# A change to a kernel

A Trainium2 kernel in raw Bass. Each change is traced through the code before it is run; then its result is given, and at the end why.

## The inputs

From the reference program:

~~~python
kernel_name = 'mk_adaln_d1_jaxref_r8_0cb672'
_drawn_inputs = setup_inputs
def setup_inputs(seed: int=0):
    np.random.seed(seed)
    _w = jnp.asarray
    def _L0_attn_setup():
        import jax, jax.numpy as jnp
        import numpy as np
        HEADS = 8
        BLOCK = 32
        key = jax.random.key(seed)
        ks = jax.random.split(key, 4)
        b, n, d, f = (4, 512, 128, 128)
        x = jax.random.normal(ks[0], (b, n, d), dtype=jnp.float32)
        w_qkv = jax.random.normal(ks[1], (3 * d, d), dtype=jnp.float32) * d ** (-0.5)
        w_out = jax.random.normal(ks[2], (d, d), dtype=jnp.float32) * d ** (-0.5)
        b_out = jnp.zeros((d,), dtype=jnp.float32)
        proj = jax.random.normal(ks[3], (HEADS, d // HEADS, f), dtype=jnp.float32) * (d // HEADS) ** (-0.5)
        return {'x': x, 'w_qkv': w_qkv, 'w_out': w_out, 'b_out': b_out, 'proj': proj}
    _L0_attn_in = _L0_attn_setup()
    def _L0_ffn_setup():
        import jax, jax.numpy as jnp
        import numpy as np
        E, D, F, GATE_DIM = (8, 128, 512, 16)
        B, T = (2, 256)
        key = jax.random.key(seed)
        ks = jax.random.split(key, 7)
        s = 0.02
        return {'hidden_states': jax.random.normal(ks[0], (B, T, D), dtype=jnp.float32), 'w_red': jax.random.normal(ks[1], (D, GATE_DIM), dtype=jnp.float32) * s, 'wg': jax.random.normal(ks[2], (E, GATE_DIM), dtype=jnp.float32), 'w1': jax.random.normal(ks[3], (E, D, F), dtype=jnp.float32) * s, 'b1': jax.random.normal(ks[4], (E, F), dtype=jnp.float32) * s, 'w2': jax.random.normal(ks[5], (E, F, D), dtype=jnp.float32) * s, 'b2': jax.random.normal(ks[6], (E, D), dtype=jnp.float32) * s}
    _L0_ffn_in = _L0_ffn_setup()
    _L0_c = _w((lambda *s: np.random.randn(*s).astype(np.float32) * 0.05)(4, 128))
    _L0_wmod = _w((lambda *s: np.random.randn(*s).astype(np.float32) * 0.05)(128, 6 * 128) * 128 ** (-0.5))
    _d = {'L0_attn_x': _L0_attn_in['x'], 'L0_attn_w_qkv': _L0_attn_in['w_qkv'], 'L0_attn_w_out': _L0_attn_in['w_out'], 'L0_attn_b_out': _L0_attn_in['b_out'], 'L0_attn_proj': _L0_attn_in['proj'], 'L0_ffn_w_red': _L0_ffn_in['w_red'], 'L0_ffn_wg': _L0_ffn_in['wg'], 'L0_ffn_w1': _L0_ffn_in['w1'], 'L0_ffn_b1': _L0_ffn_in['b1'], 'L0_ffn_w2': _L0_ffn_in['w2'], 'L0_ffn_b2': _L0_ffn_in['b2'], 'L0_c': _L0_c, 'L0_wmod': _L0_wmod}
    _x0 = _d['L0_attn_x']
    _d['L0_attn_x'] = jax.random.normal(jax.random.fold_in(jax.random.key(seed), 1), (4, 1024, 128), dtype=_x0.dtype)
    del _x0
    return _d
def setup_inputs(seed=0):
    import zlib
    import numpy as np
    out = dict(_drawn_inputs(seed))
    spreads = {'L0_attn_b_out': (0.0, 0.341)}
    factors = {'L0_attn_proj': 8.0,
     'L0_ffn_w_red': 8.0,
     'L0_ffn_wg': 8.0,
     'L0_ffn_w1': 8.0,
     'L0_ffn_b1': 8.0,
     'L0_ffn_w2': 8.0,
     'L0_ffn_b2': 23.641}
    for name, (base, spread) in spreads.items():
        noise = np.random.default_rng([zlib.crc32(name.encode()), seed]).standard_normal(out[name].shape)
        drawn = base * np.exp(spread * noise) if base else spread * noise
        out[name] = jnp.asarray(drawn.astype(out[name].dtype))
    for name, factor in factors.items():
        out[name] = (out[name] * factor).astype(out[name].dtype)
    return out
~~~

## The kernel

This version passes the check below. Parts that the changes do not touch are left out, as marked.

~~~python
from contextlib import ExitStack
import concourse.bass as bass
from concourse import mybir
P = 128
ALU = mybir.AluOpType
ACT = mybir.ActivationFunctionType
AX = mybir.AxisListType
F32 = mybir.dt.float32
F32R = mybir.dt.float32r
BF16 = mybir.dt.bfloat16
I32 = mybir.dt.int32
EPS = 1e-5
def adaln_kernel(nc, x, w_qkv, w_out, b_out, proj, w_red, wg, w1, b1_t, w2, b2, c_cols, wmod, out):
    B, N, D = x.shape
# ... lines 15 to 17 left out
    T = B * N
    NT = T // P
    TG = 4
    GT = TG * P
    NG = T // GT
    GB_ = N // GT
    BLK = 32
    NC = P // BLK
    VW = HD + 1
    HH = H // 2
    FC = F // P
# ... lines 29 to 34 stand in the diff
    BODY = HEAD + (SLOTS - 1 - HEAD) // RING * RING
    R = 3 * D + 1
    assert D == P and FEAT == P and H * HD == P and HH == NC and 2 * HD == BLK
    xf = x.rearrange("b n d -> (b n) d")
    of = out.rearrange("b n d -> (b n) d")
    sorted_rows = nc.dram_tensor("sorted_rows", [DUMMY + P, R], F32, kind="Internal").ap()
    ctx = ExitStack()
    with ctx:
        def sb(name, shape, dt=F32):
            return ctx.enter_context(nc.sbuf_tensor(name, shape, dt))
        def sem(name):
            return ctx.enter_context(nc.semaphore(name))
        x_all = sb("x_all", [P, NT, D])
# ... lines 48 to 55 left out
        wo_g = sb("wo_g", [P, B, P])
        bout_bc = sb("bout_bc", [P, D])
        wmod_sb = sb("wmod_sb", [P, 6 * D])
        cT = sb("cT", [P, B])
        ecT = sb("ecT", [P, B])
        siluT = sb("siluT", [P, B])
# ... lines 62 to 69 stand in the diff
        wg_sq = sb("wg_sq", [E, GD])
        wg_n = sb("wg_n", [E, 4])
        wg_u = sb("wg_u", [E, GD])
        wgT = sb("wgT", [GD, E])
        w_gate = sb("w_gate", [P, E])
# ... lines 75 to 78 left out
        before = sb("before", [P, P], BF16)
# ... lines 80 to 82 left out
        ids = sb("ids", [P, NT])
        pad_rec = sb("pad_rec", [P, R])
# ... lines 85 to 97 left out
        phi = sb("phi", [P, 4, 2, GT])
        a_sb = sb("a_sb", [P, 2, HH, TG, BLK])
        vbd = sb("vbd", [P, TG, H, NC, VW])
        den = sb("den", [P, TG * NC])
        rden = sb("rden", [P, TG * NC])
# ... lines 103 to 114 stand in the diff
        lge = sb("lge", [P, TG, E])
        lgs = sb("lgs", [P, TG])
        score = sb("score", [P, TG])
        cand = sb("cand", [P, TG, E])
        cmax = sb("cmax", [P, TG])
        pick = sb("pick", [P, TG, E], BF16)
        carry = sb("carry", [P, E])
# ... lines 122 to 138 stand in the diff
        endt = sb("endt", [P, 2, E])
        skip = sb("skip", [P, E])
        past = sb("past", [P, SLOTS, E])
        hop = sb("hop", [P, SLOTS, E])
        expf = sb("expf", [P, 2, SLOTS])
        rowf = sb("rowf", [P, 2, SLOTS])
        region0 = sb("region0", [P, E])
        tiles128 = sb("tiles128", [P, NT])
        slot_no = sb("slot_no", [P, SLOTS])
        exp_i = sb("exp_i", [P, SLOTS], I32)
        row_i = sb("row_i", [P, SLOTS], I32)
        carry_i = sb("carry_i", [P, E], I32)
        rin = sb("rin", [P, RING, R])
# ... lines 152 to 158 left out
        tok = sb("tok", [P, RING], I32)
# ... lines 160 to 166 left out
        l_attn = sem("l_attn"); l_mod = sem("l_mod"); l_c = sem("l_c"); l_gate = sem("l_gate"); l_x0 = sem("l_x0"); l_x = sem("l_x")
        l_exp = sem("l_exp")
        c_pool = sem("c_pool"); c_dve = sem("c_dve"); c_mix = sem("c_mix"); c_exp = sem("c_exp"); set_silu = sem("set_silu")
        p_mix = sem("p_mix"); p_cols = sem("p_cols"); p_wv = sem("p_wv"); p_rows = sem("p_rows"); p_turn = sem("p_turn"); p_gate = sem("p_gate")
        set_khi = sem("set_khi"); set_mix = sem("set_mix"); set_cols = sem("set_cols"); set_wv = sem("set_wv"); set_rows = sem("set_rows")
        set_mod = sem("set_mod"); c_mod = sem("c_mod"); set_turn = sem("set_turn"); set_gate = sem("set_gate"); set_wg = sem("set_wg")
        set_perm = sem("set_perm"); c_wg = sem("c_wg"); c_wgr = sem("c_wgr"); set_wog = sem("set_wog"); set_bout = sem("set_bout")
# ... lines 174 to 184 stand in the diff
        f_out = [sem(f"f_out{b}") for b in range(RING)]
        block = ctx.enter_context(nc.Block())
        def pad_region(eng, e):
            row = eng.value_load(carry_i[0:1, e:e + 1], min_val=e * REGION, max_val=e * REGION + T)
            eng.dma_start(sorted_rows[bass.ds(row, P), :], pad_rec[:, :]).then_inc(s_tail, 16)
        @block.sync
        def _(sp):
            sp.dma_start(wqkv_sb[:, :, :], w_qkv.rearrange("(j r) d -> r j d", j=3)).then_inc(l_attn, 16)
            sp.dma_start(proj_bd[:, 0, :], proj.rearrange("h k f -> (h k) f")).then_inc(l_attn, 16)
            xt = xf.rearrange("(t p) d -> p t d", p=P)
            sp.dma_start(x_all[:, 0:TG, :], xt[:, 0:TG, :]).then_inc(l_x0, 16)
            sp.dma_start(cT[:, :], c_cols).then_inc(l_c, 16)
            sp.dma_start(wmod_sb[:, :], wmod).then_inc(l_mod, 16)
            sp.dma_start(wo_sb[:, :], w_out).then_inc(l_gate, 16)
            sp.dma_start(bout_bc[:, :], b_out.rearrange("(a d) -> a d", a=1).partition_broadcast(P)).then_inc(l_gate, 16)
            sp.dma_start(wred_sb[:, :], w_red).then_inc(l_gate, 16)
            sp.dma_start(wg_sb[:, :], wg).then_inc(l_gate, 16)
            sp.dma_start(x_all[:, TG:NT, :], xt[:, TG:NT, :]).then_inc(l_x, 16)
            by_expert = w1b2[:, :].rearrange("p (e f) -> p e f", e=E)
            sp.dma_start(by_expert[:, :, 0:F], w1.rearrange("e d f -> d e f")).then_inc(l_exp, 16)
            sp.dma_start(w2_sb[:, :].rearrange("p (e c d) -> p e c d", e=E, c=FC),
                         w2.rearrange("e (c p) d -> p e c d", p=P)).then_inc(l_exp, 16)
            sp.dma_start(b1_cols[:, :], b1_t).then_inc(l_exp, 16)
# ... lines 208 to 223 stand in the diff
            sp.wait_ge(s_table, 2)
            first_rows = [sp.value_load(row_i[0:1, s:s + 1], min_val=0, max_val=DUMMY) for s in range(RING)]
            sp.wait_ge(s_tail, 16 * (E + 1))
            sp.wait_ge(s_scat, 16 * NT)
            def load_slot(s, b):
                row = sp.value_load(row_i[0:1, bass.ds(s, 1)], min_val=0, max_val=DUMMY)
                sp.dma_start(rin[:, b, :], sorted_rows[bass.ds(row, P), :]).then_inc(f_in[b], 16)
            def reload_slot(s, b):
                sp.wait_ge(f_yd, s - RING + 1)
                load_slot(s, b)
            for s, row in enumerate(first_rows):
                sp.dma_start(rin[:, s, :], sorted_rows[bass.ds(row, P), :]).then_inc(f_in[s], 16)
            with sp.Fori(RING, WHOLE - RING + 1, RING) as s:
# ... lines 237 to 241 left out
        def _(pool):
            g_ = nc.gpsimd
            g_.memset(ident[:, :], 0.0).then_inc(c_pool, 1)
            g_.memset(ones_b[:, :], 1.0).then_inc(c_pool, 1)
            g_.memset(blk_mask[:, :, :], 1.0).then_inc(c_pool, 1)
            g_.memset(neg_half[:, :], -0.5)
            g_.iota(tiles128[:, :], [[P, NT]], base=0, channel_multiplier=0, allow_small_or_imprecise_dtypes=True)
            g_.iota(region0[:, :], [[REGION, E]], base=0, channel_multiplier=0, allow_small_or_imprecise_dtypes=True)
            g_.iota(slot_no[:, :], [[1, SLOTS]], base=0, channel_multiplier=0, allow_small_or_imprecise_dtypes=True)
            g_.iota(rev[:, :], [[-1, E]], base=E, channel_multiplier=0, allow_small_or_imprecise_dtypes=True)
            g_.iota(ids[:, :], [[P, NT]], base=0, channel_multiplier=1,
                    allow_small_or_imprecise_dtypes=True).then_inc(c_pool, 1)
            pool.wait_ge(c_pool, 4)
            g_.affine_select(out=ident[:, :], in_=ident[:, :], compare_op=ALU.not_equal, fill=1.0,
                             base=0, pattern=[[-1, P]], channel_multiplier=1).then_inc(c_pool, 1)
            g_.affine_select(out=before[:, :], in_=ones_b[:, :], compare_op=ALU.is_gt, fill=0.0,
                             base=0, pattern=[[1, P]], channel_multiplier=-1).then_inc(c_pool, 1)
            g_.affine_select(out=blk_mask[:, :, :], in_=blk_mask[:, :, :], compare_op=ALU.is_ge, fill=0.0,
                             base=0, pattern=[[-BLK, NC], [0, VW]], channel_multiplier=1).then_inc(c_pool, 1)
            pool.wait_ge(c_pool, 7)
            g_.affine_select(out=blk_mask[:, :, :], in_=blk_mask[:, :, :], compare_op=ALU.is_ge, fill=0.0,
                             base=BLK - 1, pattern=[[BLK, NC], [0, VW]], channel_multiplier=-1).then_inc(c_pool, 1)
            pool.wait_ge(l_attn, 32)
            g_.affine_select(out=proj_bd[:, 1:H, :], in_=proj_bd[:, 0:1, :].broadcast_to([P, H - 1, FEAT]),
# ... lines 266 to 268 left out
            g_.affine_select(out=proj_bd[:, :, :], in_=proj_bd[:, :, :], compare_op=ALU.is_ge, fill=0.0,
                             base=HD - 1, pattern=[[HD, H], [0, FEAT]], channel_multiplier=-1).then_inc(c_pool, 1)
            def rsqrt(out, in_, done):
                n = in_.shape[0]
                g_.tensor_tensor(out, in_, neg_half[0:n, 0:in_.shape[1]], ALU.pow).then_inc(done, 1)
            def norm1_apply(g):
                pool.wait_ge(l_x, 16)
                pool.wait_ge(s_ln1, 3 * g + 3)
                rsqrt(ln1_rs[:, :], ln1_ve[:, :], s_rs1)
                g_.tensor_tensor(xc[:, :, :], x_all[:, bass.ds(g * TG, TG), :], ln1_mv[:, :, 0:1].broadcast_to([P, TG, D]),
                                 ALU.subtract).then_inc(s_xc, 1)
                pool.wait_ge(s_rs1, g + 1)
                pool.wait_ge(s_xc, g)
                pool.wait_ge(s_xt, g)
                g_.tensor_tensor(xn[:, :, :], xc[:, :, :], ln1_rs[:, :].unsqueeze(2).broadcast_to([P, TG, D]),
                                 ALU.mult).then_inc(s_xn, 1)
            pool.wait_ge(s_ln1, 3)
            rsqrt(ln1_rs[:, :], ln1_ve[:, :], s_rs1)
            def setup_rows():
                pool.wait_ge(set_mod, 1)
                pool.wait_ge(set_turn, 1)
                g_.tensor_tensor(wo_g[:, :, :], woT[:, :].unsqueeze(1).broadcast_to([P, B, P]), mod_bc[:, :, 0, :],
# ... lines 291 to 293 left out
                g_.tensor_tensor(mod_bc[:, :, 0, :], mod_bc[:, :, 0, :],
                                 bout_bc[:, :].unsqueeze(1).broadcast_to([P, B, D]), ALU.mult).then_inc(set_bout, 1)
            def wait_then(s, value):
                pool.wait_ge(s, value)
                pool.sem_inc(seq_pool, 1)
            def residual_base(g, first):
# ... lines 300 to 304 left out
                g_.tensor_tensor(xb[:, :, :], x_all[:, bass.ds(g * TG, TG), :],
                                 mod_bc[:, bass.ds(g // GB_, 1), 0, :].broadcast_to([P, TG, D]), ALU.add).then_inc(s_xb, 1)
            def split_lo(g):
                pool.wait_ge(s_hi, g + 1)
                g_.tensor_tensor(hT_lo[:, bass.ds(g % 2, 1), :].rearrange("p a n -> p (a n)"), hT[:, :],
                                 hT_hi[:, bass.ds(g % 2, 1), :].rearrange("p a n -> p (a n)").bitcast(F32), ALU.subtract).then_inc(s_lo, 1)
            def norm2_scale(g, first):
                pool.wait_ge(s_rs2, g + 1)
                pool.wait_ge(s_nh, g + 1)
                g_.tensor_tensor(h2[:, :, :], h2[:, :, :], ln2_rs[:, :].unsqueeze(2).broadcast_to([P, TG, D]), ALU.mult).then_inc(s_nm, 1)
# ... lines 315 to 360 stand in the diff
                    build_scale(g - 2, firstp2)
                if prev:
                    pool.wait_ge(s_ln2, 3 * g)
                    rsqrt(ln2_rs[:, :], ln2_ve[:, :], s_rs2)
            split_lo(0)
# ... lines 366 to 373 stand in the diff
            residual_base(NG - 1, False)
            scatter(NG - 3)
            pool.wait_ge(s_ln2, 3 * NG)
            rsqrt(ln2_rs[:, :], ln2_ve[:, :], s_rs2)
            build_scale(NG - 2, False)
            scatter(NG - 2)
            build_scale(NG - 1, False)
            scatter(NG - 1)
            def put(s, b):
                wait_then(f_yd, s + 1)
                g_.indirect_dma_start(out=of[:, :], out_offset=bass.IndirectOffsetOnAxis(ap=tok[:, b:b + 1], axis=0),
                                      in_=yo[:, b, :], in_offset=None, bounds_check=T - 1,
                                      oob_is_err=False).then_inc(f_out[b], 16)
            with pool.Fori(0, WHOLE - RING + 1, RING) as s:
# ... lines 388 to 394 left out
        def _(act):
# ... lines 396 to 400 left out
            def exp_head(g, h, between):
                act.wait_ge(s_x, 2 * (H * g + h + 1))
                if not (isinstance(g, int) and g == 0 and h < 2):
                    act.wait_ge(s_phi, 2 * (H * g + h - 1))
                nc.scalar.activation(ebuf[:, h % 2, :, :], x_ps[h % 2], ACT.Relu, scale=-1.0).then_inc(s_neg, 1)
                between()
                act.wait_ge(s_neg, H * g + h + 1)
# ... lines 408 to 414 left out
            def keep_hT(g, first):
# ... lines 416 to 418 left out
                else:
                    act.wait_ge(s_v, g)
                    act.wait_ge(s_lo, g)
                nc.scalar.activation(hT[:, :], t_ps, ACT.Identity, bias=modT[:, 0, bass.ds(g, 1)],
                                     scale=modT[:, 1, bass.ds(g, 1)]).then_inc(s_ht, 1)
            def keep_v(g, first):
# ... lines 425 to 427 left out
                nc.scalar.copy(vals[:, :, :, :].rearrange("p t h d -> p (t h d)"), t_ps).then_inc(s_vs, 1)
            def keep_h2T(g):
                act.wait_ge(s_h2t, g + 1)
                nc.scalar.copy(h2T[:, :, :].rearrange("p t d -> p (t d)"), t_ps if is_last(g) else m_ps).then_inc(s_h2ts, 1)
            def keep_logits(g):
                act.wait_ge(s_lg, g + 1)
                if not (isinstance(g, int) and g == 0):
                    act.wait_ge(s_lgd, g)
                nc.scalar.copy(lg_sb[:, :, :].rearrange("p t e -> p (t e)"), (ps[:, 6, :] if is_last(g) else m_ps)[:, 0:TG * E]).then_inc(s_lgs, 1)
# ... lines 437 to 439 left out
            def step(g, now, prev, prev2, nxt, first=False, first2=False):
                for h in range(H):
                    def older():
                        if h < 2 and prev:
                            keep_a(g - 1, h + 6, first2)
                        if h >= 2 and now:
                            keep_a(g, h - 2, first)
                    if h == 3 and prev2:
                        keep_h2T(g - 2)
                    if h == 4 and prev2:
                        keep_logits(g - 2)
                    if now:
                        exp_head(g, h, older)
                    else:
                        older()
                    if h == 0 and now:
                        keep_v(g, first)
                    if h == 5 and prev2:
                        gate_exp(g - 2)
                    if h == 5 and nxt:
                        keep_hT(g + 1, False)
# ... lines 461 to 463 left out
            step(0, True, False, False, True, first=True)
            step(1, True, True, False, True, first2=True)
            with act.Fori(2, NG - 1) as g:
                step(g, True, True, True, True)
            step(NG - 1, True, True, True, False)
# ... lines 469 to 474 left out
            act.wait_ge(s_table, 1)
# ... lines 476 to 481 left out
            def gelu(s, b):
                e = act.value_load(exp_i[0:1, bass.ds(s, 1)], min_val=0, max_val=E - 1)
                for j in range(FC // 2):
                    act.wait_ge(f_h, 2 * s + j + 1)
                    for i in range(2):
                        c_ = 2 * j + i
                        last = nc.scalar.activation(gT[:, b, c_, :], h_ps[b][:, j, i * P:(i + 1) * P], ACT.Gelu,
                                                    bias=b1_cols[:, bass.ds(e * FC + c_, 1)])
                last.then_inc(f_g, 1)
            act.wait_ge(s_table, 2)
            act.wait_ge(l_exp, 64)
            keep_in(0, 0)
            with act.Fori(0, WHOLE - RING + 1, RING) as s:
# ... lines 495 to 502 left out
        def _(pe):
            mm = nc.tensor.matmul
            def keep_busy(n, bank):
                for _ in range(n):
                    mm(bank, ones_b[:, :], ones_b[:, :].unsqueeze(1).broadcast_to([P, 4, P]), start=True, stop=True)
# ... lines 508 to 514 left out
            def turn_xn(g, first):
                pe.wait_ge(s_xn, g + 1)
                if not first:
                    pe.wait_ge(s_vs, g)
# ... lines 519 to 525 left out
            for j in range(2):
                last = mm(ps[:, 6, 8 * j:8 * j + B], wmod_sb[:, j * D:(j + 1) * D], siluT[:, :], start=True, stop=True)
# ... lines 528 to 548 left out
            def feats(g, h):
                if h == 0:
                    pe.wait_ge(s_lo, g + 1)
                if isinstance(g, int) and g == 0 and h < 2:
                    pe.wait_ge(set_mix, h + 1)
                hi, lo = (part[:, bass.ds(g % 2, 1), :].rearrange("p a n -> p (a n)") for part in (hT_hi, hT_lo))
                for j in range(2):
                    if not (isinstance(g, int) and g == 0 and h < 2):
# ... lines 557 to 560 left out
            def scores(g, h):
                pe.wait_ge(s_phi, 2 * (H * g + h + 1))
                if not (isinstance(g, int) and g == 0 and h == 0):
                    pe.wait_ge(s_asb, H * g + h)
                for t in range(TG):
                    for c_ in range(NC):
                        at = t * P + c_ * BLK
                        last = mm(a_ps[c_ * BLK:(c_ + 1) * BLK, t * BLK:(t + 1) * BLK],
                                  phi[:, h % 4, 1, at:at + BLK], phi[:, h % 4, 0, at:at + BLK], start=True, stop=True)
# ... lines 570 to 580 left out
            def project_out(g, bank=m_ps):
                pe.wait_ge(s_ot, g + 1)
                pe.wait_ge(set_wog, 1)
                for t in range(TG):
                    last = mm(bank[:, t * P:(t + 1) * P], oT[:, t, :], wo_g[:, bass.ds(g // GB_, 1), :].rearrange("p a d -> p (a d)"),
                              start=True, stop=True)
                last.then_inc(s_y, 1)
            def values(g):
                if isinstance(g, int) and g == 0:
# ... lines 590 to 594 left out
            def turn_h2(g, bank=m_ps):
                pe.wait_ge(s_h2, g + 1)
                for t in range(TG):
                    last = nc.tensor.transpose(bank[:, t * P:(t + 1) * P], h2m_of(g)[:, t, :], ident[:, :])
# ... lines 599 to 613 left out
            def step(g, prev, prev2, nxt):
                for h in range(H):
                    feats(g, h)
                    if h == 0:
                        values(g)
                    if h == 3 and prev2:
                        gate(g - 2)
                    if h == 5 and prev:
                        if prev2:
                            pe.wait_ge(s_lgs, g - 1)
                        project_out(g - 1)
                    if h == 7 and prev2:
                        pe.wait_ge(s_x2, g)
                        rank(g - 2)
                    if h < 2 and prev:
                        scores(g - 1, h + 6)
                    if h >= 2:
                        scores(g, h - 2)
                    if isinstance(g, int) and g == 0:
                        if h < B:
                            setup_rows(h)
                        if h == 5:
                            setup_turns()
                        if h == 7:
                            setup_gate()
                    if h == 0 and prev:
                        if isinstance(g, int) and g == 1:
                            pe.wait_ge(set_gate, 1)
                        apply_values(g - 1, 0, isinstance(g, int) and g == 1)
                    if h == 2 and prev2:
                        if not (isinstance(g, int) and g == 2):
                            pe.wait_ge(s_pos, g - 2)
                        pe.wait_ge(s_x2, g - 1)
                        turn_h2(g - 2)
                    if h == 2 and prev:
                        apply_values(g - 1, 1, False)
                    if h == 5 and nxt:
# ... lines 651 to 657 stand in the diff
                scores(NG - 1, H - 2 + half)
                keep_busy(5, x_ps[0][:, 0, :])
                apply_values(NG - 1, half, False)
            pe.wait_ge(s_pos, NG - 2)
            turn_h2(NG - 2)
# ... lines 663 to 665 left out
            pe.wait_ge(s_lgs, NG - 1)
# ... lines 667 to 671 left out
            pe.wait_ge(s_pos, NG - 1)
# ... lines 673 to 685 left out
            def expert_of(s):
                return pe.value_load(exp_i[0:1, bass.ds(s, 1)], min_val=0, max_val=E - 1)
            def outer(s, b, e):
                if not (isinstance(s, int) and s < 2):
                    pe.wait_ge(f_s, 2 * (s - 2) + 1)
                pe.wait_ge(f_g, s + 1)
                for c_ in range(FC):
                    last = mm(ps[:, 6 + b % 2, 0:D], gT[:, b % 2, c_, :], w2_sb[:, bass.ds(e * (FC * D) + c_ * D, D)],
# ... lines 694 to 696 left out
            pe.wait_ge(s_table, 2)
            pe.wait_ge(l_exp, 64)
            pe.wait_ge(s_pos, NG)
# ... lines 700 to 710 left out
            with pe.Fori(HEAD, BODY - RING + 1, RING) as s:
# ... lines 712 to 719 left out
        def _(dve):
            v = nc.vector
            v.memset(pad_rec[:, 0:3 * D], 0.0)
            v.memset(pad_rec[:, 3 * D:R], float(T)).then_inc(c_dve, 1)
            def norm1_stats(g, tiles, first):
# ... lines 725 to 728 left out
                for t in tiles:
                    last = v.bn_stats(ln1_st[:, t, :], x_all[:, bass.ds(g * TG + t, 1), :].rearrange("p a d -> p (a d)"))
                if TG - 1 in tiles:
                    last.then_inc(s_ln1, 1)
            def norm1_moments(g):
                dve.wait_ge(s_ln1, 3 * g + 1)
                dve.sem_inc(seq_dve, 1)
# ... lines 736 to 741 left out
            def split_hi(g, first):
# ... lines 743 to 745 left out
                v.tensor_copy(hT_hi[:, bass.ds(g % 2, 1), :].rearrange("p a n -> p (a n)"), hT[:, :]).then_inc(s_hi, 1)
# ... lines 747 to 755 left out
            dve.wait_ge(s_rs1, 1)
# ... lines 757 to 765 left out
            for i in range(2):
# ... lines 767 to 770 left out
                if i == 0:
                    dve.wait_ge(p_cols, 1)
                    v.tensor_copy(modT[:, 0, :].rearrange("p (b r) -> p b r", b=B), ps[:, 6, 0:B].unsqueeze(2).broadcast_to([P, B, GB_]))
                    v.tensor_scalar(modT[:, 1, :].rearrange("p (b r) -> p b r", b=B), ps[:, 6, 8:8 + B].unsqueeze(2).broadcast_to([P, B, GB_]),
# ... lines 775 to 782 left out
            v.tensor_copy(silu_bc[:, :, :], siluT[:, :].unsqueeze(2).broadcast_to([P, B, P])).then_inc(set_silu, 1)
            v.tensor_copy(carry[:, :], region0[:, :]).then_inc(s_cr, 1)
            v.tensor_copy(vbd[:, :, :, :, HD:VW].rearrange("p t h c o -> p (t h) (c o)"),
                          blk_mask[:, :, 0].unsqueeze(1).broadcast_to([P, TG * H, NC])).then_inc(c_dve, 1)
            def setup_rows(b):
                dve.wait_ge(p_rows, b + 1)
                v.tensor_copy(mod_bc[:, b, :, :].rearrange("p j d -> p (j d)"), m_ps).then_inc(set_rows, 1)
# ... lines 790 to 801 left out
            rows = mod_bc[:, :, 0:4:3, :]
            def setup_mod_a():
                dve.wait_ge(set_rows, B)
                v.tensor_scalar(signs[:, :, :, :], rows, 0.0, 2.0, ALU.is_ge, ALU.mult)
                for j in range(2):
                    last = v.scalar_tensor_tensor(out=mags[:, :, j, :], in0=rows[:, :, j, :], scalar=-1.0, in1=rows[:, :, j, :],
                                                  op0=ALU.mult, op1=ALU.max)
                last.then_inc(c_mod, 1)
            def setup_mod_b():
                v.tensor_scalar(mod_bc[:, :, 2, :], mod_bc[:, :, 2, :], 1.0, None, ALU.add)
                dve.wait_ge(c_mod, 1)
                v.tensor_scalar(mags[:, :, :, :], mags[:, :, :, :], 0.25, None, ALU.max).then_inc(c_mod, 1)
                dve.wait_ge(c_mod, 2)
                for j in range(2):
                    last = v.scalar_tensor_tensor(out=rows[:, :, j, :], in0=signs[:, :, j, :], scalar=-1.0, in1=mags[:, :, j, :],
# ... lines 817 to 826 left out
            def features(g, h):
                if not (isinstance(g, int) and g == 0 and h < 4):
                    dve.wait_ge(s_a, H * g + h - 3)
                for j in range(2):
                    dve.wait_ge(s_exp, 2 * (H * g + h) + j + 1)
                    v.scalar_tensor_tensor(out=phi[:, h % 4, j, :], in0=x_ps[h % 2][:, j, :], scalar=0.0,
                                           in1=ebuf[:, h % 2, j, :], op0=ALU.max, op1=ALU.add).then_inc(s_phi, 1)
            def keep_values(g, c, first):
                dve.wait_ge(s_vs, g + 1)
# ... lines 836 to 849 left out
            def normalise_out(g, half):
                dve.wait_ge(s_nrm, 2 * (2 * g + half) + 2)
                v.tensor_tensor(o_sb[:, :, half, :], o3[:, :, 0:HD], rden[:, :].unsqueeze(2).broadcast_to([P, TG * NC, HD]),
                                ALU.mult).then_inc(s_on, 1)
            def turn_o(g, first):
                dve.wait_ge(s_on, 2 * g + 2)
                if not first:
                    dve.wait_ge(s_y, g)
                v.transpose(oT[:, :, :].rearrange("p t s -> p (t s)"), o_sb[:, :, :, :].rearrange("p u s d -> p (u s d)")).then_inc(s_ot, 1)
# ... lines 859 to 869 stand in the diff
            def norm2_moments(g):
                dve.wait_ge(s_ln2, 3 * g + 1)
                dve.sem_inc(seq_dve, 1)
                for t in range(TG):
# ... lines 874 to 877 left out
            def norm2_center(g, tiles, first):
                if not first:
                    dve.wait_ge(s_h2, g)
                for t in tiles:
                    last = v.scalar_tensor_tensor(out=h2[:, t, :], in0=x2_of(g)[:, t, :], scalar=ln2_mv[:, t, 0:1],
                                                  in1=mod_bc[:, bass.ds(g // GB_, 1), 2, :].rearrange("p a d -> p (a d)"),
                                                  op0=ALU.subtract, op1=ALU.mult)
                if TG - 1 in tiles:
                    last.then_inc(s_nh, 1)
            def norm2_scale_last():
                dve.wait_ge(s_rs2, NG)
                dve.wait_ge(s_nh, NG)
                v.tensor_tensor(h2[:, :, :], h2[:, :, :], ln2_rs[:, :].unsqueeze(2).broadcast_to([P, TG, D]), ALU.mult).then_inc(s_nm, 1)
                dve.wait_ge(s_nm, NG)
                v.tensor_tensor(h2m_of(NG - 1), h2[:, :, :], mod_bc[:, B - 1:B, 1, :].broadcast_to([P, TG, D]),
                                ALU.add).then_inc(s_h2, 1)
            def route_max(g):
                dve.wait_ge(s_lgs, g + 1)
                v.tensor_reduce(top[:, :], lg_sb[:, :, :], AX.X, ALU.max).then_inc(s_rt, 1)
            def route_below(g):
                dve.wait_ge(s_rt, 3 * g + 1)
                v.tensor_tensor(lgd[:, :, :], lg_sb[:, :, :], top[:, :].unsqueeze(2).broadcast_to([P, TG, E]), ALU.subtract).then_inc(s_lgd, 1)
            def route_first(g):
                dve.wait_ge(s_lgd, g + 1)
                v.scalar_tensor_tensor(out=cand[:, :, :], in0=lgd[:, :, :], scalar=0.0,
                                       in1=rev[:, :].unsqueeze(1).broadcast_to([P, TG, E]), op0=ALU.is_ge, op1=ALU.mult).then_inc(s_rt, 1)
# ... lines 904 to 906 left out
                v.tensor_tensor(pick[:, :, :], cand[:, :, :], cmax[:, :].unsqueeze(2).broadcast_to([P, TG, E]),
                                ALU.is_equal).then_inc(s_pick, 1)
            def score_sum(g):
                dve.wait_ge(s_ex, g + 1)
                v.tensor_reduce(lgs[:, :], lge[:, :, :], AX.X, ALU.add).then_inc(s_gs, 1)
            def score_inverse(g, first):
                dve.wait_ge(s_gs, g + 1)
                if not first:
                    dve.wait_ge(s_gbs, g)
                v.reciprocal(score[:, :], lgs[:, :]).then_inc(s_sc, 1)
            def position_rows(g):
                dve.wait_ge(s_rk, g + 1)
                dve.wait_ge(s_cr, g + 1)
                v.tensor_tensor(posf[:, :, :], m_ps[:, 0:TG * E].rearrange("p (t e) -> p t e", e=E),
                                carry[:, :].unsqueeze(1).broadcast_to([P, TG, E]), ALU.add).then_inc(s_ps, 1)
            def position_own(g):
                dve.wait_ge(s_ps, 2 * g + 1)
                v.tensor_tensor(carry[:, :], m_ps[:, TG * E:(TG + 1) * E], carry[:, :], ALU.add).then_inc(s_cr, 1)
                v.tensor_tensor(posr3[:, :, :], posf[:, :, :], pick[:, :, :], ALU.mult).then_inc(s_ps, 1)
            def position_sum(g):
                dve.wait_ge(s_ps, 2 * g + 2)
# ... lines 928 to 936 stand in the diff
                    if isinstance(g, int) and g == 0:
                        if h == 0:
                            setup_norms()
                        if h < B:
# ... lines 941 to 950 left out
                    if h == 0:
                        if prev:
                            normalise_sum(g - 1, 0)
                        if nxt:
                            norm1_stats(g + 1, range(TG // 2), False)
                        if prev:
                            normalise_inverse(g - 1, 0)
                        if nxt:
                            norm1_stats(g + 1, range(TG // 2, TG), False)
                        if prev:
                            normalise_out(g - 1, 0)
                    if h == 2:
                        if prev:
                            normalise_sum(g - 1, 1)
                        if nxt:
                            norm1_moments(g + 1)
                        if prev:
                            normalise_inverse(g - 1, 1)
                        if nxt:
                            norm1_variance(g + 1)
                        if prev:
# ... lines 972 to 976 left out
                    if h == 4:
                        if prev2:
                            route_max(g - 2)
                        keep_values(g, 2, first)
                        if prev2:
                            route_below(g - 2)
                        keep_values(g, 3, first)
                        if prev2:
                            route_first(g - 2)
                    if h == 5 and prev:
                        residual(g - 1)
                    if h == 5 and nxt:
                        split_hi(g + 1, False)
                    if h == 6:
                        if prev2:
                            score_sum(g - 2)
                        if prev:
                            norm2_stats(g - 1)
                        if prev2:
                            score_inverse(g - 2, firstp2)
                        if prev:
                            norm2_moments(g - 1)
                    if h == 7:
                        if prev2:
                            position_rows(g - 2)
                        if prev:
                            norm2_center(g - 1, range(0, 1), firstp)
                        if prev2:
                            position_own(g - 2)
                        if prev:
                            norm2_center(g - 1, range(1, 2), firstp)
                        if prev2:
                            position_sum(g - 2)
                        if prev:
                            norm2_center(g - 1, range(2, TG), firstp)
                        if prev2:
                            position_out(g - 2, firstp2)
            step(0, False, False, True, first=True)
            step(1, True, False, True, firstp=True)
            step(2, True, True, True, firstp2=True)
            with dve.Fori(3, NG - 1) as g:
                step(g, True, True, True)
            step(NG - 1, True, True, False)
            for half in range(2):
                normalise_sum(NG - 1, half)
                normalise_inverse(NG - 1, half)
                normalise_out(NG - 1, half)
            turn_o(NG - 1, False)
# ... lines 1025 to 1047 left out
            v.tensor_copy(carry_i[:, :], carry[:, :]).then_inc(s_table, 1)
            position_out(NG - 1, False)
            v.tensor_tensor(cnt[:, :], carry[:, :], region0[:, :], ALU.subtract).then_inc(s_tab, 1)
            dve.wait_ge(s_tab, 1)
            v.tensor_tensor(full[:, :, :], cnt[:, :].unsqueeze(2).broadcast_to([P, E, NT]),
                            tiles128[:, :].unsqueeze(1).broadcast_to([P, E, NT]), ALU.is_gt).then_inc(s_tab, 1)
            dve.wait_ge(s_tab, 2)
            v.tensor_reduce(nt[:, :], full[:, :, :], AX.X, ALU.add).then_inc(s_tab, 1)
            dve.wait_ge(s_tab, 3)
            v.tensor_scalar(skip[:, :], nt[:, :], -float(P), float(REGION), ALU.mult, ALU.add)
            v.tensor_copy(endt[:, 0, :], nt[:, :]).then_inc(s_tab, 1)
            src, n = 0, 4
            for sh in (1, 2, 4):
                dve.wait_ge(s_tab, n)
                v.tensor_copy(endt[:, 1 - src, 0:sh], endt[:, src, 0:sh])
                v.tensor_tensor(endt[:, 1 - src, sh:E], endt[:, src, sh:E], endt[:, src, 0:E - sh], ALU.add).then_inc(s_tab, 1)
                src, n = 1 - src, n + 1
            dve.wait_ge(s_tab, 7)
            v.tensor_tensor(past[:, :, :], slot_no[:, :].unsqueeze(2).broadcast_to([P, SLOTS, E]),
                            endt[:, src, :].unsqueeze(1).broadcast_to([P, SLOTS, E]), ALU.is_ge).then_inc(s_tab, 1)
            dve.wait_ge(s_tab, 8)
            v.tensor_tensor(hop[:, :, :], past[:, :, :], skip[:, :].unsqueeze(1).broadcast_to([P, SLOTS, E]), ALU.mult)
            v.tensor_reduce(expf[:, 0, :], past[:, :, :], AX.X, ALU.add).then_inc(s_tab, 1)
            dve.wait_ge(s_tab, 9)
            v.tensor_scalar(exp_i[:, :], expf[:, 0, :], float(E - 1), None, ALU.min)
            v.tensor_reduce(rowf[:, 0, :], hop[:, :, :], AX.X, ALU.add).then_inc(s_tab, 1)
            dve.wait_ge(s_tab, 10)
            v.scalar_tensor_tensor(out=rowf[:, 1, :], in0=slot_no[:, :], scalar=float(P), in1=rowf[:, 0, :],
                                   op0=ALU.mult, op1=ALU.add).then_inc(s_tab, 1)
            dve.wait_ge(s_tab, 11)
            v.tensor_scalar(row_i[:, :], rowf[:, 1, :], float(DUMMY), None, ALU.min).then_inc(s_table, 1)
            dve.wait_ge(s_table, 2)
            def expert_of(s):
                return dve.value_load(exp_i[0:1, bass.ds(s, 1)], min_val=0, max_val=E - 1)
            def take_weights(s, b):
                e = dve.value_load(exp_i[0:1, bass.ds(s, 1)], min_val=0, max_val=E - 1)
                v.tensor_copy(w_slot[b], w1b2[:, bass.ds(e * (F + D), F + D)]).then_inc(f_w, 1)
            def finish(s, b, k):
                dve.wait_ge(f_w, s + 1)
                dve.wait_ge(f_y, s + 1)
                v.tensor_tensor(y1[:, b % 2, :], ps[:, 6 + b % 2, 0:D], w_slot[b][:, F:F + D], ALU.add).then_inc(f_s, 1)
                if not (isinstance(s, int) and s < RING):
                    dve.wait_ge(f_out[b], 16 * k)
                v.tensor_copy(tok[:, b:b + 1], rin[:, b, 3 * D:R])
                dve.wait_ge(f_s, 2 * s + 1)
                v.tensor_tensor(y2[:, b % 2, :], y1[:, b % 2, :], rin[:, b, 2 * D:3 * D], ALU.mult).then_inc(f_s, 1)
                dve.wait_ge(f_s, 2 * s + 2)
# ... lines 1095 to 1103 left out
            with dve.Fori(HEAD + 1, BODY - RING + 2, RING) as s:
# ... lines 1105 to 1131 left out
~~~

## The check

Each version is built for the chip and then run in the instruction-level simulator with its race detector on. The run must end, and the outputs must be finite and agree with the reference within bounds. A version can fail by a data race, a semaphore race, a deadlock, NaN or inf, wrong values, a read of memory that it has not written, or a refusal by the build. The simulator fills memory that was never written with NaN and refuses most reads of bytes that still belong to an earlier tile.

## Change 1, to the kernel above

~~~diff
--- before.py
+++ after.py
@@ -29,6 +29,7 @@
     REGION = T + P
     DUMMY = E * REGION
     SLOTS = NT + E - 1
+    RECS = 3
     RING = 6
     WHOLE = SLOTS // RING * RING
     HEAD = RING - 1
@@ -62,8 +63,6 @@
         silu_bc = sb("silu_bc", [P, B, P])
         modT = sb("modT", [P, 2, NG])
         mod_bc = sb("mod_bc", [P, B, 4, D])
-        signs = sb("signs", [P, B, 2, D])
-        mags = sb("mags", [P, B, 2, D])
         wred_sb = sb("wred_sb", [P, GD])
         wredT = sb("wredT", [GD, P])
         wg_sb = sb("wg_sb", [E, GD])
@@ -103,12 +102,10 @@
         o_sb = sb("o_sb", [P, TG * NC, 2, HD])
         oT = sb("oT", [P, TG, P])
         xb = sb("xb", [P, TG, D])
-        x2 = sb("x2", [P, TG, D])
         ln2_st = sb("ln2_st", [P, TG, 6])
         ln2_mv = sb("ln2_mv", [P, TG, 2])
         ln2_rs = sb("ln2_rs", [P, TG])
         h2 = sb("h2", [P, TG, D])
-        h2m = sb("h2m", [P, TG, D])
         h2T = sb("h2T", [P, TG, P])
         top = sb("top", [P, TG])
         lgd = sb("lgd", [P, TG, E])
@@ -122,17 +119,23 @@
         posf = sb("posf", [P, TG, E])
         posr3 = sb("posr3", [P, TG, E])
         posr = sb("posr", [P, TG])
-        pos = sb("pos", [P, TG], I32)
+        pos = sb("pos", [P, RECS, TG], I32)
         lg_sb = sb("lg_sb", [P, TG, E])
-        rec = sb("rec", [P, TG, R])
-        rec_last = phi[:, :, :, :].rearrange("p a b n -> p (a b n)")[:, 0:TG * R].rearrange("p (t r) -> p t r", t=TG)
-        pos_last = sb("pos_last", [P, TG], I32)
+        rec = sb("rec", [P, RECS, TG * R])
+        signs = rec[:, 2, 0:2 * B * D].rearrange("p (b j d) -> p b j d", b=B, j=2)
+        mags = rec[:, 1, 0:2 * B * D].rearrange("p (b j d) -> p b j d", b=B, j=2)
+        def rec_of(g):
+            if isinstance(g, int):
+                return rec[:, g % RECS, :].rearrange("p (t r) -> p t r", t=TG)
+            return rec[:, bass.ds(g % RECS, 1), :].rearrange("p a (t r) -> p (a t) r", t=TG)
+        def pos_of(g):
+            return pos[:, bass.ds(g % RECS, 1), :].rearrange("p a t -> p (a t)")
         def is_last(g):
             return isinstance(g, int) and g == NG - 1
         def x2_of(g):
-            return rec_last[:, :, D:2 * D] if is_last(g) else x2[:, :, :]
+            return rec_of(g)[:, :, D:2 * D]
         def h2m_of(g):
-            return rec_last[:, :, 0:D] if is_last(g) else h2m[:, :, :]
+            return rec_of(g)[:, :, 0:D]
         cnt = sb("cnt", [P, E])
         full = sb("full", [P, E, NT])
         nt = sb("nt", [P, E])
@@ -174,11 +177,11 @@
         s_x = sem("s_x"); s_a = sem("s_a"); s_av = sem("s_av"); s_y = sem("s_y"); s_xt = sem("s_xt")
         s_v = sem("s_v"); s_h2t = sem("s_h2t"); s_lg = sem("s_lg"); s_rk = sem("s_rk")
         s_exp = sem("s_exp"); s_asb = sem("s_asb"); s_ht = sem("s_ht"); s_h2ts = sem("s_h2ts"); s_ex = sem("s_ex")
-        s_neg = sem("s_neg"); s_xb = sem("s_xb"); s_rec = sem("s_rec"); s_gbs = sem("s_gbs"); s_scat = sem("s_scat")
+        s_neg = sem("s_neg"); s_xb = sem("s_xb"); s_gbs = sem("s_gbs"); s_scat = sem("s_scat")
         s_phi = sem("s_phi"); s_ln1 = sem("s_ln1"); s_xn = sem("s_xn"); s_vbd = sem("s_vbd"); s_nrm = sem("s_nrm")
         s_on = sem("s_on"); s_ot = sem("s_ot"); s_x2 = sem("s_x2"); s_ln2 = sem("s_ln2"); s_h2 = sem("s_h2")
         s_rt = sem("s_rt"); s_pick = sem("s_pick"); s_sc = sem("s_sc"); s_lgd = sem("s_lgd"); s_ps = sem("s_ps"); s_pos = sem("s_pos")
-        s_hi = sem("s_hi"); s_lo = sem("s_lo"); s_vs = sem("s_vs"); s_nh = sem("s_nh"); s_lgs = sem("s_lgs"); s_ids = sem("s_ids"); s_xc = sem("s_xc"); s_nm = sem("s_nm"); s_gs = sem("s_gs"); s_pr = sem("s_pr"); f_s = sem("f_s"); seq_pool = sem("seq_pool"); seq_dve = sem("seq_dve"); seq_sp = sem("seq_sp"); s_rs1 = sem("s_rs1"); s_rs2 = sem("s_rs2"); s_tab = sem("s_tab"); s_cr = sem("s_cr"); s_table = sem("s_table"); s_tail = sem("s_tail")
+        s_hi = sem("s_hi"); s_lo = sem("s_lo"); s_vs = sem("s_vs"); s_nh = sem("s_nh"); s_lgs = sem("s_lgs"); s_ids = sem("s_ids"); s_xc = sem("s_xc"); s_nm = sem("s_nm"); s_gs = sem("s_gs"); s_pr = sem("s_pr"); f_s = sem("f_s"); seq_pool = sem("seq_pool"); seq_dve = sem("seq_dve"); s_rs1 = sem("s_rs1"); s_rs2 = sem("s_rs2"); s_tab = sem("s_tab"); s_cr = sem("s_cr"); s_table = sem("s_table"); s_tail = sem("s_tail")
         f_in = [sem(f"f_in{b}") for b in range(RING)]
         f_t = sem("f_t"); f_table = sem("f_table"); f_ts = sem("f_ts"); f_w = sem("f_w"); f_h = sem("f_h"); f_g = sem("f_g")
         f_y = sem("f_y"); f_yd = sem("f_yd");
@@ -208,16 +211,6 @@
             sp.dma_start(by_expert[:, :, F:F + D], b2.rearrange("(a e) f -> a e f", a=1).partition_broadcast(P)).then_inc(l_exp, 16)
             sp.wait_ge(c_dve, 1)
             sp.dma_start(sorted_rows[DUMMY:DUMMY + P, :], pad_rec[:, :]).then_inc(s_tail, 16)
-            def copy_record(g, first):
-                sp.wait_ge(s_h2, g + 1)
-                sp.sem_inc(seq_sp, 1)
-                if not first:
-                    sp.wait_ge(s_scat, 16 * TG * g)
-                sp.dma_start(rec[:, :, 0:D], h2m[:, :, :]).then_inc(s_rec, 16)
-                sp.dma_start(rec[:, :, D:2 * D], x2[:, :, :]).then_inc(s_rec, 16)
-            copy_record(0, True)
-            with sp.Fori(1, NG - 1) as g:
-                copy_record(g, False)
             sp.wait_ge(s_table, 1)
             for e in range(E // 2):
                 pad_region(sp, e)
@@ -315,46 +308,44 @@
                 pool.wait_ge(s_nm, g + 1)
                 if not first:
                     pool.wait_ge(s_h2t, g)
-                    pool.wait_ge(s_rec, 32 * g)
-                g_.tensor_tensor(h2m[:, :, :], h2[:, :, :], mod_bc[:, bass.ds(g // GB_, 1), 1, :].broadcast_to([P, TG, D]),
+                g_.tensor_tensor(h2m_of(g), h2[:, :, :], mod_bc[:, bass.ds(g // GB_, 1), 1, :].broadcast_to([P, TG, D]),
                                  ALU.add).then_inc(s_h2, 1)
             def build_scale(g, first):
                 pool.wait_ge(s_sc, g + 1)
-                if not first and not is_last(g):
-                    wait_then(s_scat, 16 * TG * g)
-                if is_last(g):
-                    pool.wait_ge(s_h2, NG)
-                to = rec_last if is_last(g) else rec
+                to = rec_of(g)
                 g_.tensor_copy(to[:, :, 3 * D:3 * D + 1], ids[:, bass.ds(g * TG, TG)].unsqueeze(2)).then_inc(s_ids, 1)
                 g_.tensor_tensor(to[:, :, 2 * D:3 * D], mod_bc[:, bass.ds(g // GB_, 1), 3, :].broadcast_to([P, TG, D]),
                                  score[:, :].unsqueeze(2).broadcast_to([P, TG, D]), ALU.mult).then_inc(s_gbs, 1)
-            def scatter(g):
-                pool.wait_ge(s_pos, g + 1)
-                pool.wait_ge(s_gbs, g + 1)
-                pool.wait_ge(s_ids, g + 1)
-                if is_last(g):
-                    pool.wait_ge(s_h2, NG)
-                else:
-                    wait_then(s_rec, 32 * (g + 1))
-                rows, rows_at = (rec_last, pos_last) if is_last(g) else (rec, pos)
-                for t in range(TG):
+            def scatter(g, tiles=range(TG)):
+                if 0 in tiles:
+                    pool.wait_ge(s_pos, g + 1)
+                    pool.wait_ge(s_gbs, g + 1)
+                    pool.wait_ge(s_ids, g + 1)
+                    pool.wait_ge(s_h2, g + 1)
+                for t in tiles:
                     g_.indirect_dma_start(out=sorted_rows[:, :],
-                                          out_offset=bass.IndirectOffsetOnAxis(ap=rows_at[:, t:t + 1], axis=0),
-                                          in_=rows[:, t, :], in_offset=None).then_inc(s_scat, 16)
+                                          out_offset=bass.IndirectOffsetOnAxis(ap=pos[:, g % RECS, t:t + 1], axis=0),
+                                          in_=rec[:, g % RECS, t * R:(t + 1) * R], in_offset=None).then_inc(s_scat, 16)
             def step(g, nxt=False, prev=False, prev2=False, prev3=False, firstp=False, firstp2=False):
                 if prev2:
                     norm2_scale(g - 2, firstp2)
                 if prev3:
-                    scatter(g - 3)
+                    scatter(g - 3, [0])
                 if prev:
                     residual_base(g - 1, firstp)
+                if prev3:
+                    scatter(g - 3, [1])
                 if nxt:
                     norm1_apply(g + 1)
+                if prev3:
+                    scatter(g - 3, [2])
                 if isinstance(g, int) and g == 0:
                     pool.wait_ge(c_wg, 3)
                     rsqrt(wg_n[:, 2:3], wg_n[:, 1:2], c_wgr)
                 if nxt:
                     split_lo(g + 1)
+                if prev3:
+                    scatter(g - 3, [3])
                 if isinstance(g, int) and g == 0:
                     setup_rows()
                 if prev2:
@@ -366,8 +357,7 @@
             step(0, nxt=True)
             step(1, nxt=True, prev=True, firstp=True)
             step(2, nxt=True, prev=True, prev2=True, firstp2=True)
-            step(3, nxt=True, prev=True, prev2=True, prev3=True)
-            with pool.Fori(4, NG - 1) as g:
+            for g in range(3, NG - 1):
                 step(g, nxt=True, prev=True, prev2=True, prev3=True)
             step(NG - 1, prev=True, prev2=True, prev3=True)
             norm2_scale(NG - 2, False)
@@ -651,7 +641,7 @@
                         turn_xn(g + 1, False)
             step(0, False, False, True)
             step(1, True, False, True)
-            with pe.Fori(2, NG - 1) as g:
+            for g in range(2, NG - 1):
                 step(g, True, True, True)
             step(NG - 1, True, True, False)
             for half in range(2):
@@ -859,11 +849,13 @@
             def residual(g):
                 dve.wait_ge(s_y, g + 1)
                 dve.wait_ge(s_xb, g + 1)
-                if not (isinstance(g, int) and g == 0) and not is_last(g):
-                    dve.wait_ge(s_rec, 32 * g)
+                if not (isinstance(g, int) and g < RECS):
+                    dve.wait_ge(s_scat, 16 * TG * (g - RECS + 1))
+                    dve.sem_inc(seq_dve, 1)
                 v.tensor_tensor(x2_of(g), (t_ps if is_last(g) else m_ps).rearrange("p (t d) -> p t d", t=TG), xb[:, :, :], ALU.add).then_inc(s_x2, 1)
             def norm2_stats(g):
                 dve.wait_ge(s_x2, g + 1)
+                dve.sem_inc(seq_dve, 1)
                 for t in range(TG):
                     last = v.bn_stats(ln2_st[:, t, :], x2_of(g)[:, t, :])
                 last.then_inc(s_ln2, 1)
@@ -928,9 +920,7 @@
                 v.tensor_reduce(posr[:, :], posr3[:, :, :], AX.X, ALU.add).then_inc(s_pr, 1)
             def position_out(g, first):
                 dve.wait_ge(s_pr, g + 1)
-                if not first and not is_last(g):
-                    dve.wait_ge(s_scat, 16 * TG * g)
-                v.tensor_copy((pos_last if is_last(g) else pos)[:, :], posr[:, :]).then_inc(s_pos, 1)
+                v.tensor_copy(pos_of(g), posr[:, :]).then_inc(s_pos, 1)
             def step(g, prev, prev2, nxt, first=False, firstp=False, firstp2=False):
                 for h in range(H):
                     features(g, h)
~~~

### Trace

1. The diff, hunk by hunk.
- `RECS = 3` is added.
- The `signs` and `mags` tensors go.
- `x2` and `h2m` go.
- `pos` gains three slots and `rec` becomes `[P, 3, TG*R]`. `rec_last` and `pos_last` go. `signs` and `mags` become views of `rec` slots 2 and 1.
- `s_rec` and `seq_sp` go.
- `copy_record` on SP goes.
- On Pool, `norm2_scale`, `build_scale` and `scatter` change: the `s_rec` and `s_scat` waits go, and scatter is issued a tile at a time between other work.
- The Pool and PE `Fori` loops become Python loops.
- On DVE, `residual` now waits on `s_scat` for g >= 3, `norm2_stats` gains a `sem_inc`, and `position_out` loses its `s_scat` wait.

2. Sizes. T = 4096, NT = 32, TG = 4, NG = 8, R = 385. One `rec` slot is 1540 floats, 6160 bytes. Added: 18480 for `rec` and 48 for `pos`. Removed: 4096 + 4096 + 2048 + 2048 + 6160 + 32 = 18480. Growth is 48 bytes per partition, so no space sum is needed. `signs` and `mags` take 2*4*128 = 1024 floats each, which fits in 1540.

3. Do the aliased views clash with records? `mags` (slot 1) and `signs` (slot 2) are used in the setup of `mod_bc`. Slot 1 is first written by `residual(1)` in DVE step 2, and slot 2 by `residual(2)` in step 3. Pool's `setup_rows` waits `set_mod` before any later `residual_base`, and `residual(g)` waits `s_xb >= g + 1`. For slots 1 and 2 that base comes after Pool's step 0, where `setup_rows` stands. The line signalling `set_mod` is left out. As printed, the chain from `set_mod` through `s_xb` covers both slots.

4. Are the new operands legal? `rec_of` with an int gives `p t r` with steps 385 and 1. With a register it takes one slot and merges a dim of size 1. Partitions stay in dim 0. `turn_h2` reads 128 contiguous floats per tile. Starts are multiples of 4 bytes. The scatter's source `rec[:, g % RECS, t*R:(t+1)*R]` is one contiguous row of 385 per partition. `g % RECS` on a register appears on DVE only; the kernel already uses `g % 2` that way. The Trainium skill does not say how a modulo by 3 is built.

5. Who writes each field of slot g % 3 before it is read? Columns D:2D come from `residual(g)`, 0:D from `norm2_scale(g)` or `norm2_scale_last`, and 2D:3D and 3D from `build_scale(g)`. `scatter(g)` waits `s_pos`, `s_gbs`, `s_ids` and `s_h2`, all to g + 1. `s_h2` follows `s_nm`, which follows `s_nh` and the x2 write. Every field has a writer and a wait.

6. Overwrites of a slot at g + 3. The x2 write by `residual(g)` waits `s_scat >= 64 * (g - 2)`, which is meant to cover scatters 0 to g - 3. The h2m write lies behind `s_nh` of that group, hence behind this wait. `build_scale(g)` waits `s_sc`, from `score_inverse(g)`, a later DVE instruction. `position_out(g)` is later on DVE too. PE's reading of h2m is covered by `s_h2t >= g` in Pool's wait. So every reuse hangs on the one wait in `residual`.

7. Values of that wait. For g = 0, 1 there is none, as they are ints. In the DVE loop at step 3 the register group is 2, and the threshold is 64 * 0 = 0. Step 4 gives g = 3 and 64; step 6 gives g = 5 and 192. Step 7 gives 256 for g = 6, and the epilogue 320 for g = 7. The counts equal the totals of scatters 0..g-3, four DMAs of 16 each.

8. Can other increments meet these thresholds? Take `residual(3)`, DVE step 4, threshold 64. Pool step 3 issues the four DMAs of scatter(0). Pool step 4 runs `norm2_scale(2)`, then `scatter(1, [0])`, then `residual_base(3)`, then `scatter(1, [1])`. `residual(3)` also waits `s_xb >= 4`, which only `residual_base(3)` supplies, after scatter(1) tile 0 has been issued. So when DVE relies on `s_scat >= 64`, a fifth DMA, with 16 more increments on the same semaphore, is always already issued.

9. Is scatter(0) known complete before scatter(1) is issued? Pool's removed lines were `wait_then(s_scat, 16 * TG * g)` in `build_scale` and the `s_rec` wait, itself behind SP's `s_scat` wait. The new `scatter` waits only `s_pos`, `s_gbs`, `s_ids` and `s_h2`. None follows completion of scatter(0): `residual(2)` waits for 0. So 48 increments from three tiles of scatter(0), plus any mixture of the fourth tile's with 16 from scatter(1) tile 0, can make 64.

10. Does the shared queue order them? The Trainium skill's DMA page says the sixteen engines finish independently, that nothing orders DMAs across them, and that two in-flight DMAs sharing one semaphore let a wait pass before the earlier one has landed; it asks for one semaphore per in-flight slot. Issue order on Pool does not close this. The same code keeps `f_in[b]` and `f_out[b]` separate, one per slot.

11. A middle trip and the last. For g = 5 the threshold is 192, and Pool step 6 has issued scatter(3) tile 0 before `residual_base(5)`. The pattern repeats. For g = 7 the threshold is 320; the epilogue issues `residual_base(7)` and then scatter(5), which may or may not be in flight. The consequence is a write of x2 into a slot that a scatter may still be reading, a data race behind the ambiguous wait.

12. Deadlock? `residual(g)` needs scatter(g-3), issued during Pool step g. Its last tile follows `split_lo(g + 1)`, which needs `split_hi(g + 1)` at DVE step g, h = 5. That stands after `residual(g - 1)`, not `residual(g)`. No cycle. SP's last wait, 16 * 32 = 512, still equals all scatters.

13. The unrolled loops. Pool runs g = 3..6 and PE g = 2..6 as ints. The tests `g == 0`, `g == 1`, `g == 2` and `is_last` do not misfire there, and `pos[:, g % RECS, t:t + 1]` needs the int. PSUM use is unaltered.

14. Weighing. Operands, space, writers and progress hold on the printed lines. The fault is the `s_scat` wait in `residual`: from g = 3 on, increments of scatter(g-2) are already possible when the wait for scatter(g-3) is tested, on every schedule for g = 3 to 6. The forecast is a semaphore race there first, with the record overwrite as its data-race consequence. What remains open is whether the detector treats one Pool queue as completing in order.

Verdict before the run: it fails with a semaphore race (chance of passing: 27 in 100).

### Result

The version failed with a semaphore race.

~~~text
SemaphoreRace: DVE (I-5588) waits for semaphore $150 s_scat >= 64, which can be met by Pool (I-496) (incremented it to 16), Pool (I-504) (incremented it to 32), Pool (I-515) (incremented it to 48), Pool (I-520) (incremented it to 64) and also by Pool (I-520) (incremented it to 64), Pool (I-538) (incremented it to 80), Pool (I-546) (incremented it to 96), Pool (I-557) (incremented it to 112): on hardware the wait may pass after either.
~~~

## Trying a fix

Steps 8 and 9 found this. The message's `s_scat >= 64` is `residual(3)`; I-496 to I-520 are `scatter(0)`, and I-538, I-546 and I-557 (80 to 112) belong to `scatter(1)`. Pool must see `scatter(g - 1)` complete before issuing `scatter(g)`; every threshold then becomes exact.

~~~diff
--- before.py
+++ after.py
@@ -323,4 +323,6 @@
                     pool.wait_ge(s_ids, g + 1)
                     pool.wait_ge(s_h2, g + 1)
+                    if g > 0:
+                        wait_then(s_scat, 16 * TG * g)
                 for t in tiles:
                     g_.indirect_dma_start(out=sorted_rows[:, :],
~~~

Increments past 64 * g now come after a Pool wait for exactly those 64 * g, so neither `residual` nor SP's wait for 512 meets a mixture. The awaited DMAs were issued earlier on Pool, so no cycle forms. Three slots, staggered tiles and the removed copies stay; memory is unchanged. The remaining risk is a second fault, hidden so far, in the register-selected slots or in left-out lines. Chance of passing: 84 in 100.

The patched version passed the check.

The run confirms the added Pool wait; the patched version was not run on a chip. It cures the race but adds more order than `residual` needs: no tile of `scatter(g)` is issued until `scatter(g - 1)` has landed, so the scatters of two groups are never in flight together, and later Pool work is held too. "Pool must see" is too strong: a semaphore per slot, with `residual` unrolled to pick it and SP waiting on all three, would also do.

## Why change 1 failed

The rule comes from the DMA page of the Trainium skill: two DMAs in flight must not share one semaphore where a wait is meant for the earlier alone, because engine completions of the later can fill the count of the earlier.

Before the change, `wait_then(s_scat, 16 * TG * g)` in `build_scale` kept only one group in flight, except that the last group, which had its own `rec_last`, could overlap the one before it.

By that page a chip could pass early and overwrite x2 columns that a scatter still reads (not run).

The trace in hindsight. The forecast was right. Steps 8 to 10 decided it and hold. Step 3 rested on the left-out line that signals `set_mod`; the patched version keeps those aliased views and passes the simulator. The doubt at the end of step 14 is settled for this wait: the checker does not take the increments of these DMAs of one Pool queue on `s_scat` as landing in order. The data race that step 11 named as a consequence was not reported; with the patched version's Pool wait, the wait in `residual` proves that the slot's scatter has landed.

To carry over. When a buffer gains slots and the wait that kept one DMA group in flight is dropped, check whether a cumulative wait on the shared semaphore can be filled by the next group's increments; either each in-flight slot gets its own semaphore, or the next group's increments are ordered after that wait or after the increments that it counts.
